# A change to a kernel

A Trainium2 kernel in raw Bass. Each change is traced through the code before it is run; then its result is given, and at the end why.

## The inputs

The reference program's inputs, by name, type and shape:

~~~text
x: float32 [3125, 128]
src: int32 [100000]
dst: int32 [100000]
edge_type_200: int32 [100000]
L0_gnn_rel_embed: float32 [200, 128]
L0_gnn_W_r1: float32 [128, 128]
L0_gnn_W_sl1: float32 [128, 128]
L0_gnn_W_el1: float32 [128, 128]
L0_gnn_W_r2: float32 [128, 128]
L0_gnn_W_sl2: float32 [128, 128]
L0_gnn_W_el2: float32 [128, 128]
L1_gnn_Wqk: float32 [128, 128]
L1_gnn_bqk: float32 [128]
L1_gnn_Wv: float32 [128, 128]
L1_gnn_bv: float32 [128]
L1_gnn_Wo: float32 [128, 128]
L1_gnn_bo: float32 [128]
L1_gnn_gamma: float32 [128]
L1_gnn_beta: float32 [128]
~~~

## The kernel

This version passes the check below. Parts that the changes do not touch are left out, as marked.

~~~python
from contextlib import ExitStack
import numpy as np
import concourse.bass as bass
from concourse import mybir
F32 = mybir.dt.float32
F16 = mybir.dt.float16
BF16 = mybir.dt.bfloat16
I32 = mybir.dt.int32
ALU = mybir.AluOpType
ACT = mybir.ActivationFunctionType
AX = mybir.AxisListType
N = 3125
E = 100000
D = 128
RELS = 200
NP = 125
NB = N // NP
TILES = E // NP
RH = 2
RL = RELS // RH
PL = NB + RH
EPS = 1e-5
SLOPE = (1.0 / 8.0 + 1.0 / 3.0) / 2.0
# ... lines 24 to 67 stand in the diff
    flat, counts, work, ident, ident_h = T["counts_flat"], T["counts"], T["work"], T["ident"], T["ident_h"]
# ... lines 69 to 178 stand in the diff
            def link(ins):
                steps[0] += 1
# ... lines 181 to 251 stand in the diff
            for b in range(8):
                pe.matmul(psum[:, b, :], zeros[:, 0:128], zeros, start=True, stop=True)
# ... lines 254 to 365 stand in the diff
    counts, work, small = T["counts"], T["work"], T["small"]
    def sem(name):
        return ctx.enter_context(nc.semaphore("c_" + name))
    P1 = places_of_layers(work)
    rel_parts, wr, ws, rel_f, ones_h = (P1[k] for k in ("rel_parts", "wr", "ws", "rel_f", "ones_h"))
    norm, iso, some = small[:, 0, :], small[:, 1, :], small[:, 2, :]
    at = HN_B
    def place(rows, cols, dt, size):
        nonlocal at
        v = view(work, at, rows, cols, dt)
        at += cols * size
        assert at <= PARTS_B + HN_B
        return v
    node_i, dest_i, type_i = (place(NP, TILES, I32, 4) for _ in range(3))
    node, dest, kind = (v.bitcast(F32) for v in (node_i, dest_i, type_i))
    ramp_i = place(NP, NP, I32, 4)
    ramp = ramp_i.bitcast(F32)
    hot_l = place(NP, NP, F32, 4)
    hot_r = place(NP, NP, F32, 4)
    zeros = place(NP, NP, F32, 4)
    top, bad, one = place(NP, 1, F32, 4), place(NP, 1, F32, 4), place(NP, 1, F32, 4)
    local = ExitStack()
    ps_deg = local.enter_context(nc.psum_tensor("c_deg", [128, 512], F32))
    ps_bad = local.enter_context(nc.psum_tensor("c_bad", [128, 512], F32))
    ps_cnt = local.enter_context(nc.psum_tensor("c_cnt", [128, 512], F32))
    wts, rel_step = T["wts1"], T["rel_step1"]
    ones_set, deg_done, deg_step, root_done, bad_ready, bad_sum, flagged = (
        sem(n) for n in ("ones_set", "deg_done", "deg_step", "root_done", "bad_ready", "bad_sum", "flagged"))
    edges_in, ramp_set, prep, hot, used, block_sum, block_out, again = (
        sem(n) for n in ("edges_in", "ramp_set", "prep", "hot", "used", "block_sum", "block_out", "again"))
    PLANES = ((0, NB, node, NP), (NB, PL, kind, RL))
    with nc.Block() as block:
        @block.sync
        def _(sp):
            sp.dma_start(rel_f, rel_embed.rearrange("(h p) f -> p h f", p=RL)).then_inc(wts, 16)
            sp.dma_start(wr, w_r).then_inc(wts, 16)
            sp.dma_start(ws[:, 0:D], w_sl).then_inc(wts, 16)
            sp.dma_start(ws[:, D:], w_el).then_inc(wts, 16)
            sp.wait_ge(flagged, 1)
            flag = sp.alloc_register("again_sp")
            sp.reg_load(flag, T["flag"][0:1, 0:1])
            with sp.If_ne(flag, 0):
                with nc.allow_non_contiguous_dma("the second path loads the edges one by one"):
                    for t, v in ((node_i, src), (dest_i, dst), (type_i, rel)):
                        sp.dma_start(t, v.rearrange("(t p) -> p t", p=NP)).then_inc(edges_in, 16)
        @block.gpsimd
        def _(pool):
            pool.wait_ge(flagged, 1)
            flag = pool.alloc_register("again_pool")
            pool.reg_load(flag, T["flag"][0:1, 0:1])
            with pool.If_ne(flag, 0):
                pool.iota(ramp_i, pattern=[[1, NP]], base=0, channel_multiplier=0).then_inc(ramp_set, 1)
        def degrees(pe, done):
            for j in range(NB):
                for h in range(RH):
                    last = pe.matmul(ps_deg[0:NP, j:j + 1], counts[0:RL, NB + h, j * NP:(j + 1) * NP], ones_h, start=h == 0, stop=h == RH - 1)
            last.then_inc(done, 1)
        @block.tensor
        def _(pe):
            pe.wait_ge(ones_set, 2)
            degrees(pe, deg_done)
            pe.wait_ge(bad_ready, 1)
            pe.matmul(ps_bad[0:1, 0:1], bad, one, start=True, stop=True).then_inc(bad_sum, 1)
            pe.wait_ge(flagged, 1)
            flag = pe.alloc_register("again_pe")
            pe.reg_load(flag, T["flag"][0:1, 0:1])
            with pe.If_ne(flag, 0):
                pe.wait_ge(prep, 5)
                for p0, p1, keys, rows in PLANES:
                    with pe.Fori(p0, p1) as j:
                        with pe.Fori(0, NB) as c:
                            out = ps_cnt[0:rows, 0:NP]
                            pe.wait_ge(block_out, j * NB + c + 1)
                            pe.matmul(out, zeros[:, 0:rows], zeros, start=True, stop=False)
                            with pe.Fori(1, TILES + 1) as t:
                                pe.wait_ge(hot, (j * NB + c) * TILES + t)
                                pe.matmul(out, hot_l[:, 0:rows], hot_r, start=False, stop=False).then_inc(used, 1)
                            pe.matmul(out, zeros[:, 0:rows], zeros, start=False, stop=True).then_inc(block_sum, 1)
                pe.wait_ge(block_out, PL * NB + 1)
                degrees(pe, again)
        def norms(dve):
            dve.tensor_scalar(iso, ps_deg[0:NP, 0:NB], 0.0, None, ALU.is_equal).then_inc(deg_step, 1)
            dve.tensor_scalar(some, ps_deg[0:NP, 0:NB], 0.0, None, ALU.is_gt).then_inc(deg_step, 1)
            dve.tensor_scalar(norm, ps_deg[0:NP, 0:NB], 1.0, None, ALU.max).then_inc(deg_step, 1)
        @block.scalar
        def _(act):
            act.wait_ge(deg_step, 3)
            act.activation(norm, norm, ACT.Sqrt).then_inc(root_done, 1)
            act.wait_ge(flagged, 1)
            flag = act.alloc_register("again_act")
            act.reg_load(flag, T["flag"][0:1, 0:1])
            with act.If_ne(flag, 0):
                act.wait_ge(deg_step, 7)
                act.activation(norm, norm, ACT.Sqrt).then_inc(root_done, 1)
        @block.vector
        def _(dve):
# ... lines 462 to 465 left out
            dve.tensor_reduce(top, ps_deg[0:NP, 0:NB], AX.X, ALU.max).then_inc(ones_set, 1)
            dve.wait_ge(ones_set, 3)
            dve.scalar_tensor_tensor(bad, top, float(MOST), T["outside"][:, :], ALU.is_ge, ALU.add).then_inc(bad_ready, 1)
            dve.wait_ge(root_done, 1)
            dve.reciprocal(norm, norm).then_inc(deg_step, 1)
            dve.wait_ge(bad_sum, 1)
            dve.tensor_scalar(T["flag"][:, :], ps_bad[0:1, 0:1], 0.0, None, ALU.is_gt).then_inc(flagged, 1)
            dve.wait_ge(wts, 16 * 4)
            for s in range(3):
                dve.tensor_copy(rel_parts[:, :, s, :], rel_f).then_inc(rel_step, 1)
                dve.wait_ge(rel_step, 2 * s + 1)
                dve.tensor_tensor(rel_f, rel_f, rel_parts[:, :, s, :], ALU.subtract).then_inc(rel_step, 1)
                dve.wait_ge(rel_step, 2 * s + 2)
            dve.wait_ge(flagged, 1)
            flag = dve.alloc_register("again_dve")
# ... lines 481 to 510 left out
def places_of_layers(work):
    at = 0
    found = {}
    def place(name, rows, cols, dt, size):
        nonlocal at
        found[name] = view(work, at, rows, cols, dt)
        at += cols * size
        assert at <= WORK
# ... lines 519 to 531 left out
LB = 2
PARTS_B = NB * 3 * D * 2
HN_B = NB * D * 4
def message_layer(nc, ctx, T, layer, w_r, w_sl, w_el, aux):
    counts, work, small, ident, ident_h = T["counts"], T["work"], T["small"], T["ident"], T["ident_h"]
    last_layer = layer == 2
    L = f"l{layer}_"
    def sem(name):
        return ctx.enter_context(nc.semaphore(L + name))
# ... lines 541 to 543 left out
    at = P1["end"]
    def place(rows, cols, dt, size):
        nonlocal at
        v = view(work, at, rows, cols, dt)
        at += cols * size
        assert at <= WORK
        return v
# ... lines 551 to 553 left out
    if last_layer:
# ... lines 555 to 559 left out
        mv = place(NP, LB * 2, F32, 4).rearrange("p (b k) -> p b k", k=2)
        rstd = place(NP, LB, F32, 4)
        mark = place(1, 1, F32, 4)
        power = place(NP, 1, F32, 4)
        power_set = sem("power_set")
        qk_t = hn
    norm, iso, some = small[:, 0, :], small[:, 1, :], small[:, 2, :]
    local = ExitStack()
    def ps(name, shape):
        return local.enter_context(nc.psum_tensor(L + name, shape, F32))
# ... lines 570 to 575 left out
    turned, turned_out, summed, summed_out = sem("turned"), sem("turned_out"), sem("summed"), sem("summed_out")
    self_done, agg_done, el_out, step, chunk_done = sem("self_done"), sem("agg_done"), sem("el_out"), sem("step"), sem("chunk_done")
    x_in, x2_ready, x2_out, h3_ready, h3_out = sem("x_in"), sem("x2_ready"), sem("x2_out"), sem("h3_ready"), sem("h3_out")
    var_done, root_done, h3_turned, h3_t_out, qk_done, qk_out = (sem(n) for n in ("var_done", "root_done", "h3_turned", "h3_t_out", "qk_done", "qk_out"))
    FULL = NB // LB
    with nc.Block() as block:
        @block.sync
        def _(sp):
            if last_layer:
# ... lines 585 to 589 left out
                def chunk(c, nb):
                    known = isinstance(c, int)
                    at, before, this = (v if known else sp.snap(v) for v in (c * (LB * NP), c * 16, c + 1))
                    rows = lambda v: v[bass.ds(at, nb * NP), :].rearrange("(b p) f -> p b f", p=NP)
# ... lines 594 to 608 left out
        def _(pool):
# ... lines 610 to 620 left out
        def _(pe):
            def own(c, nb):
                for b in range(nb):
                    for s in range(3):
# ... lines 625 to 628 left out
                        last = pe.matmul(ps_h[:, b * NP:(b + 1) * NP], lhs, ident_h[0:NP, 0:NP], start=s == 0, stop=s == 2)
                last.then_inc(turned, 1)
            def sums(c, nb, first=False):
                cols = bass.ds(c * (LB * NP), nb * NP)
# ... lines 633 to 637 left out
                for h in range(RH):
                    for s in range(3):
                        last = pe.matmul(ps_g[:, 0:nb * NP], rel_parts[:, h, s, :], counts[0:RL, NB + h, cols], start=False, stop=h == RH - 1 and s == 2)
                last.then_inc(summed, 1)
            def h3_turn(c, nb):
                pe.wait_ge(h3_ready, c + 1)
                for b in range(nb):
                    last = pe.transpose(ps_x[:, b * NP:(b + 1) * NP], xc[:, b, :], ident[0:NP, 0:NP])
# ... lines 646 to 706 left out
            def rows(c, nb):
                act.wait_ge(qk_done, c + 1)
                act.activation(qk_t[:, bass.ds(c * (LB * NP), nb * NP)], ps_q[:, 0:nb * NP], ACT.Identity, bias=bqk).then_inc(qk_out, 1)
# ... lines 710 to 731 left out
                def link(ins):
                    done[0] += 1
                    ins.then_inc(step, 1)
                    dve.wait_ge(step, c * per + done[0])
# ... lines 736 to 780 left out
AB = 4
CLIP = 5.0
def attention(nc, ctx, T, wv, bv, wo, bo, gamma, beta, x2, h3d, out):
    counts, work, small = T["counts"], T["work"], T["small"]
    def sem(name):
        return ctx.enter_context(nc.semaphore("a_" + name))
    at = 0
    def place(rows, cols):
        nonlocal at
        v = view(work, at, rows, cols, F32)
        at += cols * 4
        assert at <= WORK
        return v
    WIDE = AB * NP
# ... lines 795 to 797 left out
    ones, zero, power = place(NP, 1), place(NP, 1), place(NP, 1)
# ... lines 799 to 801 left out
    mv = place(NP, 2 * 2).rearrange("p (b k) -> p b k", k=2)
    rstd = place(NP, 2)
    mark = place(1, 1)
# ... lines 805 to 811 left out
    local = ExitStack()
# ... lines 813 to 818 left out
    n_done, hv_out, v_done, v_out, f_done, inv_step, step = (sem(n) for n in ("n_done", "hv_out", "v_done", "v_out", "f_done", "inv_step", "step"))
# ... lines 820 to 824 left out
    FIRST = (4, 15)
# ... lines 826 to 963 left out
            def take(c, nb):
                act.wait_ge(pv_done, (c + 1) * NB)
                act.copy(hv[:, 0:nb * NP], ps_o[:, 0:nb * NP]).then_inc(hv_out, 1)
# ... lines 967 to 1115 left out
def program(nc, x, src, dst, rel, rel_embed, w_r1, w_sl1, w_el1, w_r2, w_sl2, w_el2, wqk, bqk, wv, bv, wo, bo, gamma, beta, out):
    h_dram = nc.dram_tensor("h_nodes", (NP, NB * D), F32).ap()
    x2 = nc.dram_tensor("x_after_messages", (N, D), F32).ap()
    h3 = nc.dram_tensor("h_attention", (N, D), F32).ap()
    with ExitStack() as ctx:
        def sb(name, shape, dt):
            return ctx.enter_context(nc.sbuf_tensor(name, shape, dt))
        flat = sb("counts", [128, PL * NS], F16)
        T = {"counts_flat": flat, "counts": flat[:, :].rearrange("p (h d) -> p h d", d=NS),
             "work": sb("work", [128, WORK // 4], F32), "ident": sb("ident", [128, 128], F32),
             "ident_h": sb("ident_h", [128, 128], F16), "small": sb("small", [NP, 3, NB], F32), "outside": sb("outside", [NP, 1], F32),
             "flag": sb("flag", [1, 1], I32)}
        T["hn_in"] = [ctx.enter_context(nc.semaphore(f"hn_in{i}")) for i in range(5)]
        build_counts(nc, ctx, T, src, dst, rel, x, h_dram)
        T["wts1"] = ctx.enter_context(nc.semaphore("weights1_in"))
        T["rel_step1"] = ctx.enter_context(nc.semaphore("rel_step"))
# ... lines 1132 to 1137 left out
def kernel(**inputs):
# ... lines 1139 to 1142 left out
    for name in _INS:
        a = np.ascontiguousarray(inputs[name])
        arrays[f"in_{name}"] = a
        args.append(nc.dram_tensor(f"in_{name}", a.shape, mybir.dt.from_np(a.dtype), kind="ExternalInput").ap())
# ... lines 1147 to 1150 left out
~~~

## The check

Each version is built for the chip and then run in the instruction-level simulator with its race detector on. The run must end, and the outputs must be finite and agree with the reference within bounds. A version can fail by a data race, a semaphore race, a deadlock, NaN or inf, wrong values, a read of memory that it has not written, or a refusal by the build. The simulator fills memory that was never written with NaN and refuses most reads of bytes that still belong to an earlier tile.

## Change 1, to the kernel above

~~~diff
--- before.py
+++ after.py
@@ -24,44 +24,67 @@
 WORK = 41840
 ROUND = 1.5 * 2.0**23
 ROWS = 100
-GT = TILES // ROWS
-BT = 2 * GT
-LO = 126
+GT = 4
+RT = TILES // ROWS
+GROUPS = TILES // GT
 PAD = 19
 NS = N + PAD
-REGIONS = ((0, 24, 4, 18, (27,)), (24, 48, 6, 36, (14, 13)), (48, 68, 8, 50, (9, 9, 9)),
-           (68, 92, 10, 64, (7, 7, 7, 6)), (92, 100, 12, 72, (7, 7, 7, 6)))
-KEYS_AT = (24704, 21632, 14976, 17536, 20608)
-RING_END = 40064
+LO = 126
+LINES = ((0, 0), (15, -493), (32, -449), (50, -365))
+BATCHES = (tuple((4, w) for w in (2, 3, 3, 3, 4, 4, 4, 5, 5, 5, 5, 6, 6, 6, 7, 7, 7, 7, 8, 8))
+           + tuple((3, w) for w in (8, 9, 9, 9, 9, 10, 10, 10, 10, 11, 11, 11, 11, 11, 12, 12, 12, 12, 13, 13,
+                                    14, 14, 14, 14, 14, 14, 15, 15, 15, 16, 16, 16, 16, 16, 16, 17, 17, 17, 17, 17)))
+LONG = 20
+WM = BATCHES[-1][1]
+ONE_BANK = 95
+SPANS = (18, 36)
+FIRST = 4
 TAIL = 1844
-X_ROWS = 48
-WM = REGIONS[-1][2]
+X_GROUPS = 96
+def first_group(b):
+    return sum(n for n, _ in BATCHES[:b])
+def width(g):
+    b = 0
+    while first_group(b + 1) <= g:
+        b += 1
+    return BATCHES[b][1]
+def start(g, t):
+    a, b = LINES[t]
+    return max(0, round((2 * a * g + b) / 1024)) if t else 0
+def reach(g):
+    w = width(g)
+    assert all(start(g, t + 1) <= start(g, t) + w for t in range(GT - 1))
+    return start(g, GT - 1) + w
+assert all(reach(g) <= SPANS[g >= ONE_BANK] for g in range(GROUPS))
 def view(base, at, rows, cols, dt):
     size = {F32: 4, I32: 4, F16: 2, BF16: 2}[dt]
     v = base[0:rows, at // 4:(at + cols * size) // 4]
     return v if dt == F32 else v.bitcast(dt)
-def tile_bytes(w):
-    return (2 * LO + NB * w + RH * w) * 2
-def ring_half(work, region, half):
-    w = REGIONS[region][2]
-    at = half * (RING_END - BT * tile_bytes(w))
-    lo = view(work, at, NP, BT * 2 * LO + 2, F16)
-    at += BT * 2 * LO * 2
-    m = view(work, at, NP, BT * NB * w, F16).rearrange("p (t c) -> p t c", t=BT)
-    at += BT * NB * w * 2
-    r = view(work, at, NP, BT * RH * w, F16).rearrange("p (t c) -> p t c", t=BT)
+def one_hot_bytes(b):
+    n, w = BATCHES[b]
+    return n * GT * (2 * LO + (NB * w + w % 2) + RH * w) * 2
+HALF = tuple(max(one_hot_bytes(b) for b in range(len(BATCHES)) if b % 2 == 0 and (b < LONG) == early) for early in (True, False))
+KEYS = max(HALF[b >= LONG] + one_hot_bytes(b) - 16 * GT * first_group(b - 1) for b in range(1, len(BATCHES), 2))
+KEYS = -(-max(KEYS, HALF[1] - 16 * GT * first_group(LONG - 1)) // 16) * 16
+KEYS_END = KEYS + 16 * TILES
+def ring(work, b):
+    n, w = BATCHES[b]
+    tiles = n * GT
+    at = b % 2 * HALF[b >= LONG]
+    assert at + one_hot_bytes(b) <= KEYS + 16 * GT * first_group(max(b - 1, 0))
+    lo = view(work, at, NP, tiles * 2 * LO + 2, F16)
+    at += tiles * 2 * LO * 2
+    mw = NB * w + w % 2
+    m = view(work, at, NP, tiles * mw, F16).rearrange("p (t c) -> p t c", t=tiles)
+    at += tiles * mw * 2
+    r = view(work, at, NP, tiles * RH * w, F16).rearrange("p (t c) -> p t c", t=tiles)
     return lo, m, r
-def keys_of(work, region):
-    tiles = (REGIONS[region][1] - REGIONS[region][0]) * GT
-    lo = view(work, KEYS_AT[region], NP, tiles * 4, F16).rearrange("p (t k) -> p t k", k=4)
-    mr = view(work, KEYS_AT[region] + 8 * tiles, NP, tiles * 4, F16).rearrange("p (t k) -> p t k", k=4)
-    return lo, mr
-def banks_of(region):
-    h, found = 0, []
-    for i, n in enumerate(REGIONS[region][4]):
-        found.append((i, h, h + n))
-        h += n
-    return found
+def keys_of(work, b, count=1):
+    tiles = BATCHES[b][0] * GT
+    v = view(work, KEYS + 16 * GT * first_group(b), NP, count * tiles * 8, F16).rearrange("p (n a t k) -> p n a t k", n=count, a=2, k=4)
+    return v[:, :, 0], v[:, :, 1]
+def planes_of(g):
+    return ((0, 0, PL),) if g < ONE_BANK else ((0, 0, 14), (1, 14, PL))
 def within(nc, v, most):
     return nc.s_assert_within(v, 0, most, skip_runtime_bounds_check_because="the fields are clamped before they are packed")
 def build_counts(nc, ctx, T, src, dst, rel, x, h_dram):
@@ -69,110 +92,116 @@
     def sem(name):
         return ctx.enter_context(nc.semaphore(name))
     local = ExitStack()
-    psum = local.enter_context(nc.psum_tensor("window", [128, 8, 512], F32))
-    key_ps = psum.rearrange("p (k b) c -> p k (b c)", b=2).rearrange("p k (b c) -> p k b c", c=128)
+    psum = local.enter_context(nc.psum_tensor("sums", [128, 8, 512], F32))
+    key_ps = psum.rearrange("p (k b) c -> p k (b c)", b=2)
     def place(plane, at, rows, cols, dt):
         cells = cols * {F32: 2, I32: 2, F16: 1}[dt]
         v = flat[0:rows, plane * NS + at:plane * NS + at + cells]
         return v if dt == F16 else v.bitcast(dt)
-    edges = [place(5 + a, 100, ROWS, E // ROWS, I32) for a in range(3)]
-    dst_i, src_i, rel_i = edges
-    hi, t1, rh = (place(8 + a, 100, ROWS, E // ROWS, F32) for a in range(3))
-    key16 = [place(11 + k // 2, 100 + 1000 * (k % 2), ROWS, E // ROWS, F16) for k in range(4)]
-    loc = place(13, 100, ROWS, E // ROWS, F16)
-    iota_f = place(14, 100, 128, NB * WM, I32)
-    junk = place(15, 100, ROWS, E // ROWS, F32)
-    eight = [place(16, 100 + 16 * k, ROWS, GT, F32) for k in range(4)]
-    base, dlt, tb, nx = eight
-    shift, fields = (place(16, 200 + 16 * k, ROWS, GT, I32) for k in range(2))
-    words = place(16, 232, ROWS, 2, I32)
-    nxt_i = place(16, 236, ROWS, 1, I32)
-    gb, w_c, room_c, limit_c, nxt = (place(16, 240 + 2 * k, ROWS, 1, F32) for k in range(5))
-    bad = place(16, 260, ROWS, 4, F32)
+    EDGES = E // ROWS
+    dst_i, src_i, rel_i = (place(5 + a, 100, ROWS, EDGES, I32) for a in range(3))
+    hi, t1, rh = (place(8 + a, 100, ROWS, EDGES, F32) for a in range(3))
+    key16 = [place(11 + k // 2, 100 + EDGES * (k % 2), ROWS, EDGES, F16) for k in range(4)]
+    loc = place(13, 100, ROWS, EDGES, F16)
+    iota_f = place(14, 100, 128, NB * WM + WM % 2, I32)
+    junk = place(15, 100, ROWS, EDGES, F32)
     zeros = place(17, 100, 128, 512, F16)
+    small_at = 100
+    def tiny(cols, dt=F32):
+        nonlocal small_at
+        small_at += 2 * cols
+        return place(16, small_at - 2 * cols, ROWS, cols, dt)
+    base, tb, nx, starts = (tiny(RT) for _ in range(4))
+    group_i = tiny(RT, I32)
+    gb, after, room, limit, w_c = (tiny(2) for _ in range(5))
+    words, nxt_i = tiny(2, I32), tiny(1, I32)
+    bad = tiny(1 + 1 + 2 * RT + 2 + 1)
+    by_tile = lambda v: v.rearrange("p (h t) -> p h t", h=2)
+    over = lambda v: v[:, :, None].broadcast_to([ROWS, 2, GT])
     xs = [place(i, TAIL, NP, 5 * D, F32).rearrange("p (j f) -> p j f", f=D) for i in range(5)]
-    gone = [place(7 + i, 2200, NP, 5 * D, F16).rearrange("p (j f) -> p j f", f=D).bitcast(BF16) for i in range(5)]
-    total, minus_mean, square, rstd, shift_x = (place(6, 2200 + 2 * NB * k, NP, NB, F32) for k in range(5))
-    power = place(6, 2200 + 2 * NB * 5, NP, 1, F32)
-    iota_h = view(work, RING_END, NP, NB * WM, F16)
-    places = view(work, RING_END + NB * WM * 2, 1, 2 * ROWS, I32).rearrange("p (r k) -> p r k", k=2)
-    assert RING_END + NB * WM * 2 + 8 * ROWS <= WORK
+    stat = place(6, 2200, NP, NB * 6, F32).rearrange("p (j k) -> p j k", k=6)
+    mv = place(6, 2600, NP, NB * 2, F32).rearrange("p (j k) -> p j k", k=2)
+    rstd, shift_x = (place(7, 2200 + 2 * NB * k, NP, NB, F32) for k in range(2))
+    power, mark = place(7, 2400, NP, 1, F32), place(7, 2402, 1, 1, F32)
+    at = KEYS_END
+    iota_h = view(work, at, NP, NB * WM + WM % 2, F16)
+    at += (NB * WM + WM % 2) * 2
+    carry = view(work, at, 128, 2 * 28, F16).rearrange("p (s h) -> p s h", s=2)
+    at += 4 * 28
+    places = view(work, at, 1, GROUPS, I32)
+    assert at + 4 * GROUPS <= WORK, at + 4 * GROUPS
     hn = places_of_layers(work)["hn"]
     edges_in = [sem(f"edges_in{i}") for i in range(3)]
     next_in, words_in = sem("next_in"), sem("words_in")
-    zeros_set, consts, iota_done, next_set, limits = sem("zeros_set"), sem("consts"), sem("iota_done"), sem("next_set"), sem("limits")
+    zeros_set, consts, iota_done, next_set, tables_done = (sem(n) for n in ("zeros_set", "consts", "iota_done", "next_set", "tables_done"))
+    outside_set, carry_ready = sem("outside_set"), sem("carry_ready")
     prep, words_done, nat_done, turned = sem("prep"), sem("words_done"), sem("nat_done"), sem("turned")
-    first_keys, banks_free, later_keys = sem("first_keys"), sem("banks_free"), sem("later_keys")
+    first_keys, later_keys = sem("first_keys"), sem("later_keys")
     ring_ready, ring_free, summed, put = sem("ring_ready"), sem("ring_free"), sem("summed"), sem("put")
     x_in = [sem(f"x_in{i}") for i in range(5)]
-    sums_done, means_done, squares_done, scales_done, normed = (
-        sem(n) for n in ("sums_done", "means_done", "squares_done", "scales_done", "normed"))
+    stats_done, scales_done, normed = sem("stats_done"), sem("scales_done"), sem("normed")
     pool_step, power_set, h_out = sem("pool_step"), sem("power_set"), sem("h_out")
-    NORM = ((0, 0), (1, 0), (0, 1), (2, 0), (1, 1), (0, 2), (3, 0), (2, 1), (1, 2), (4, 0), (3, 1), (2, 2), (4, 1), (3, 2), (4, 2))
-    NORM_ROW = 8
+    STATS = (5, 8, 11, 14, 17)
+    SCALED = (32, 44, 56, 68, 80)
     with nc.Block() as block:
         @block.sync
         def _(sp):
             sp.dma_start(dst_i, dst.rearrange("(p c) -> p c", p=ROWS)).then_inc(edges_in[0], 16)
-            sp.dma_start(rel_i, rel.rearrange("(p c) -> p c", p=ROWS)).then_inc(edges_in[2], 16)
             sp.wait_ge(next_set, 1)
             with nc.allow_non_contiguous_dma("the first edge of each next row"):
                 sp.dma_start(nxt_i[0:ROWS - 1, :], dst.rearrange("(p c) -> p c", p=ROWS)[1:, 0:1]).then_inc(next_in, 16)
+            sp.dma_start(rel_i, rel.rearrange("(p c) -> p c", p=ROWS)).then_inc(edges_in[2], 16)
             for i in range(5):
                 sp.dma_start(xs[i], x.rearrange("(j p) f -> p j f", p=NP)[:, 5 * i:5 * i + 5, :]).then_inc(x_in[i], 16)
             for i in range(5):
                 sp.wait_ge(normed, 5 * (i + 1))
                 sp.dma_start(h_dram[:, 5 * D * i:5 * D * (i + 1)], xs[i].rearrange("p j f -> p (j f)")).then_inc(h_out, 16)
             sp.wait_ge(h_out, 16 * 5)
-            sp.wait_ge(ring_free, 2 + ROWS // 2 - 1)
+            sp.wait_ge(ring_free, len(BATCHES) - 1)
             for i in range(5):
                 sp.dma_start(hn[0:NP, 5 * D * i:5 * D * (i + 1)], h_dram[:, 5 * D * i:5 * D * (i + 1)]).then_inc(T["hn_in"][i], 16)
         @block.gpsimd
         def _(pool):
-            def by_row(tile, values):
-                pool.memset(tile, values[-1]).then_inc(pool_step, 1)
+            steps = [0]
+            def link(ins):
                 steps[0] += 1
-                for region in range(len(REGIONS) - 2, -1, -1):
-                    pool.wait_ge(pool_step, steps[0])
-                    ins = pool.affine_select(out=tile, in_=tile, compare_op=ALU.is_ge, fill=values[region], base=-REGIONS[region][1],
-                                             pattern=[[0, 1]], channel_multiplier=1)
-                    ins.then_inc(pool_step, 1)
-                    steps[0] += 1
+                ins.then_inc(pool_step, 1)
                 pool.wait_ge(pool_step, steps[0])
-            steps = [0]
+            def by_group(tile, values):
+                link(pool.memset(tile, values[-1][1]))
+                for (_, v), (g, _) in reversed(list(zip(values, values[1:]))):
+                    link(pool.affine_select(out=tile, in_=tile, compare_op=ALU.is_ge, fill=float(v), base=-g,
+                                            pattern=[[1, 2]], channel_multiplier=2))
             pool.memset(zeros, 0.0).then_inc(zeros_set, 1)
             pool.memset(nxt_i, N - 1).then_inc(next_set, 1)
-            last = float(N + PAD - REGIONS[-1][3])
-            by_row(limit_c, [float(TAIL - REGIONS[1][3])] * 2 + [last] * 3)
-            by_row(room_c, [float(r[3] - r[2]) for r in REGIONS])
-            by_row(w_c, [float(r[2]) for r in REGIONS])
-            for k, s in enumerate((0, 12, 18, 24, 0, 6, 12, 18)):
-                pool.memset(shift[:, k:k + 1], s).then_inc(limits, 1)
-            pool.iota(iota_f, pattern=[[1, NB * WM]], base=0, channel_multiplier=0).then_inc(iota_done, 1)
+            link(pool.iota(group_i, pattern=[[1, 2], [0, GT]], base=0, channel_multiplier=2))
+            link(pool.tensor_copy(nx, group_i))
+            for t, (a, b) in enumerate(LINES):
+                link(pool.tensor_scalar(by_tile(starts)[:, :, t], by_tile(nx)[:, :, t], a / 512, b / 1024, ALU.mult, ALU.add))
+            link(pool.tensor_scalar(starts, starts, ROUND, -ROUND, ALU.add, ALU.add))
+            link(pool.tensor_scalar(starts, starts, 0.0, None, ALU.max))
+            by_group(limit, [(0, float(TAIL - SPANS[1])), (X_GROUPS, float(N + PAD - SPANS[1]))])
+            by_group(room, [(0, float(SPANS[0] - 1)), (ONE_BANK, float(SPANS[1] - 1))])
+            widths = [(first_group(b), float(w)) for b, (_, w) in enumerate(BATCHES) if b == 0 or w != BATCHES[b - 1][1]]
+            by_group(w_c, widths)
+            pool.memset(power, -0.5).then_inc(tables_done, 1)
+            pool.iota(iota_f, pattern=[[1, NB * WM + WM % 2]], base=0, channel_multiplier=0).then_inc(iota_done, 1)
+            pool.memset(ident_h[:, :], 0.0).then_inc(consts, 1)
             pool.memset(ident[:, :], 0.0).then_inc(consts, 1)
-            pool.memset(ident_h[:, :], 0.0).then_inc(consts, 1)
             pool.wait_ge(consts, 2)
             for m in (ident_h, ident):
                 pool.affine_select(out=m[:, :], in_=m[:, :], compare_op=ALU.not_equal, fill=1.0, base=0,
                                    pattern=[[-1, 128]], channel_multiplier=1).then_inc(consts, 1)
-            pool.memset(T["outside"][:, :], 0.0).then_inc(ring_free, 2)
-            pool.memset(counts[:, :, 0:1], 0.0).then_inc(put, 4)
-            pool.memset(power, -0.5).then_inc(power_set, 1)
-            pool.wait_ge(power_set, 1)
-            def link(ins):
-                steps[0] += 1
-                ins.then_inc(pool_step, 1)
-                pool.wait_ge(pool_step, steps[0])
-            for i, phase in NORM:
+            pool.memset(carry[:, 0, :], 0.0).then_inc(carry_ready, 1)
+            pool.memset(T["outside"][:, :], 0.0).then_inc(outside_set, 1)
+            pool.wait_ge(tables_done, 1)
+            for i in range(5):
                 v = slice(5 * i, 5 * i + 5)
-                if phase == 0:
-                    pool.wait_ge(sums_done, i + 1)
-                    pool.tensor_scalar(minus_mean[:, v], total[:, v], -1.0 / D, None, ALU.mult).then_inc(means_done, 1)
-                if phase == 1:
-                    pool.wait_ge(squares_done, i + 1)
-                    link(pool.tensor_scalar(square[:, v], square[:, v], 1.0 / D, EPS, ALU.mult, ALU.add))
-                    link(pool.tensor_tensor(rstd[:, v], square[:, v], power.broadcast_to([NP, 5]), ALU.pow))
-                    pool.tensor_tensor(shift_x[:, v], minus_mean[:, v], rstd[:, v], ALU.mult).then_inc(scales_done, 1)
+                pool.wait_ge(stats_done, 5 * (i + 1))
+                link(pool.tensor_scalar(rstd[:, v], mv[:, v, 1], EPS, None, ALU.add))
+                link(pool.tensor_tensor(rstd[:, v], rstd[:, v], power.broadcast_to([NP, 5]), ALU.pow))
+                link(pool.tensor_tensor(shift_x[:, v], mv[:, v, 0], rstd[:, v], ALU.mult))
+                pool.tensor_scalar(shift_x[:, v], shift_x[:, v], -1.0, None, ALU.mult).then_inc(scales_done, 1)
         @block.vector
         def _(dve):
             steps = [0]
@@ -181,71 +210,88 @@
                 ins.then_inc(prep, 1)
                 dve.wait_ge(prep, steps[0])
             tiles = lambda v: v.rearrange("p (t c) -> p t c", c=NP)
-            dve.wait_ge(iota_done, 1)
-            dve.tensor_copy(iota_h, iota_f[0:NP, :])
+            halves = lambda v, h: v[:, h * EDGES // 2:(h + 1) * EDGES // 2]
             dve.wait_ge(edges_in[0], 16)
             link(dve.tensor_copy(base, tiles(dst_i)[:, :, 0]))
-            dve.wait_ge(limits, GT)
-            link(dve.tensor_scalar(gb, base[:, 0:1], limit_c, None, ALU.min))
-            link(dve.tensor_scalar(dlt, base, gb, room_c, ALU.subtract, ALU.min))
-            link(dve.tensor_scalar(dlt, dlt, 0.0, None, ALU.max))
-            link(dve.tensor_scalar(tb, dlt, gb, None, ALU.add))
-            link(dve.tensor_copy(fields, dlt))
-            link(dve.tensor_copy(fields[:, 0:1], gb))
-            link(dve.tensor_tensor(fields, fields, shift, ALU.logical_shift_left))
-            pair = fields.rearrange("p (a b) -> p a b", a=2)
-            link(dve.tensor_tensor(pair[:, :, 0:2], pair[:, :, 0:2], pair[:, :, 2:4], ALU.bitwise_or))
-            dve.tensor_tensor(words, pair[:, :, 0], pair[:, :, 1], ALU.bitwise_or).then_inc(words_done, 1)
-            link(dve.tensor_tensor(tiles(loc), tiles(dst_i), tb[:, :, None].broadcast_to([ROWS, GT, NP]), ALU.subtract))
+            dve.wait_ge(tables_done, 1)
+            link(dve.tensor_tensor(gb, by_tile(base)[:, :, 0], limit, ALU.min))
+            link(dve.tensor_tensor(by_tile(tb), by_tile(starts), over(gb), ALU.add))
+            dve.wait_ge(next_in, 16)
+            link(dve.tensor_copy(after[:, 0:1], gb[:, 1:2]))
+            link(dve.tensor_copy(after[:, 1:2], nxt_i))
+            link(dve.tensor_tensor(after, after, gb, ALU.subtract))
+            link(dve.tensor_tensor(after, after, room, ALU.min))
+            link(dve.tensor_scalar(after, after, 0.0, None, ALU.max))
+            dve.scalar_tensor_tensor(words, after, 4096.0, gb, ALU.mult, ALU.add).then_inc(words_done, 1)
+            link(dve.tensor_tensor(tiles(loc), tiles(dst_i), tb[:, :, None].broadcast_to([ROWS, RT, NP]), ALU.subtract))
             dve.wait_ge(edges_in[1], 16)
             link(dve.tensor_scalar(t1, src_i, float(-(NP // 2)), 1.0 / NP, ALU.add, ALU.mult))
             link(dve.tensor_scalar(hi, t1, ROUND, -ROUND, ALU.add, ALU.add))
             dve.scalar_tensor_tensor(key16[0], hi, float(-NP), src_i, ALU.mult, ALU.add).then_inc(nat_done, 1)
-            dve.scalar_tensor_tensor(key16[1], hi, w_c, loc, ALU.mult, ALU.add).then_inc(nat_done, 1)
+            for h in range(2):
+                last = dve.scalar_tensor_tensor(halves(key16[1], h), halves(hi, h), w_c[:, h:h + 1], halves(loc, h), ALU.mult, ALU.add)
+            last.then_inc(nat_done, 1)
             dve.wait_ge(edges_in[2], 16)
             link(dve.tensor_scalar(rh, rel_i, float(RL), None, ALU.is_ge))
             dve.scalar_tensor_tensor(key16[2], rh, float(-RL), rel_i, ALU.mult, ALU.add).then_inc(nat_done, 1)
-            dve.scalar_tensor_tensor(key16[3], rh, w_c, loc, ALU.mult, ALU.add).then_inc(nat_done, 1)
-            link(dve.scalar_tensor_tensor(junk[:, 1:], dst_i[:, 1:], 0.0, dst_i[:, :-1], ALU.add, ALU.is_lt))
-            link(dve.tensor_reduce(bad[:, 0:1], junk[:, 1:], AX.X, ALU.max))
-            dve.wait_ge(next_in, 16)
-            link(dve.tensor_copy(nx[:, 0:GT - 1], base[:, 1:]))
-            link(dve.tensor_copy(nx[:, GT - 1:], nxt_i))
-            link(dve.tensor_scalar(bad[:, 1:2], dst_i[:, E // ROWS - 1:], nx[:, GT - 1:], None, ALU.is_gt))
-            link(dve.tensor_tensor(nx, nx, tb, ALU.subtract))
-            link(dve.tensor_scalar(nx, nx, w_c, None, ALU.is_ge))
-            link(dve.tensor_reduce(bad[:, 2:3], nx, AX.X, ALU.max))
-            link(dve.tensor_scalar(bad[:, 3:4], base[:, 0:1], limit_c, None, ALU.is_gt))
-            link(dve.tensor_scalar(junk[0:1, 0:1], base[0:1, 0:1], 0.0, None, ALU.is_gt))
-            link(dve.tensor_tensor(bad[0:1, 3:4], bad[0:1, 3:4], junk[0:1, 0:1], ALU.add))
-            dve.wait_ge(ring_free, 1)
-            link(dve.tensor_reduce(T["outside"][0:ROWS, :], bad, AX.X, ALU.add))
-            first = REGIONS[0][1]
-            for k in range(2):
-                dve.wait_ge(turned, 2 * k + 1)
-                key = keys_of(work, 0)[0][:, :, 2 * k:2 * k + 2].rearrange("p (r b) k -> p b r k", b=GT)
-                dve.tensor_copy(key, key_ps[0:NP, 2 * k, :, 0:first, None].broadcast_to([NP, GT, first, 2])).then_inc(first_keys, 1)
-            dve.wait_ge(first_keys, 4)
-            for region, (r0, r1, w, wg, _) in enumerate(REGIONS):
-                if region:
-                    dve.wait_ge(later_keys, 16)
-                    dve.wait_ge(ring_ready, r0 // 2)
-                key_lo, key_mr = keys_of(work, region)
-                with dve.Fori(0, (r1 - r0) // 4) as it:
-                    for half in range(2):
-                        lo, m, r = ring_half(work, region, half)
-                        dve.wait_ge(ring_free, it * 2 + (r0 // 2 + half + 1))
-                        t0 = it * (2 * BT) + half * BT
-                        kl = key_lo[:, bass.ds(t0, BT), :].rearrange("p t (k two) -> p (t k) two", two=2)
-                        dve.tensor_tensor(lo[:, 0:BT * 2 * LO].rearrange("p (t c two) -> p t c two", c=LO // 2, two=2),
-                                          iota_h[:, None, 0:LO].rearrange("p o (c two) -> p o c two", two=2).broadcast_to([NP, 2 * BT, LO // 2, 2]),
-                                          kl[:, :, None, :].broadcast_to([NP, 2 * BT, LO // 2, 2]), ALU.is_equal)
-                        for k, out, n in ((0, m, NB * w), (1, r, RH * w)):
-                            key = key_mr[:, bass.ds(t0, BT), None, 2 * k:2 * k + 2]
-                            last = dve.tensor_tensor(out.rearrange("p t (c two) -> p t c two", two=2),
-                                                     iota_h[:, None, 0:n].rearrange("p o (c two) -> p o c two", two=2).broadcast_to([NP, BT, n // 2, 2]),
-                                                     key.broadcast_to([NP, BT, n // 2, 2]), ALU.is_equal)
-                        last.then_inc(ring_ready, 1)
+            for h in range(2):
+                last = dve.scalar_tensor_tensor(halves(key16[3], h), halves(rh, h), w_c[:, h:h + 1], halves(loc, h), ALU.mult, ALU.add)
+            last.then_inc(nat_done, 1)
+            dve.wait_ge(iota_done, 1)
+            dve.tensor_copy(iota_h, iota_f[0:NP, :])
+            def take_first(k):
+                n = FIRST * BATCHES[0][0] * GT
+                dve.wait_ge(turned, k + 1)
+                dve.tensor_copy(keys_of(work, 0, FIRST)[k % 2][:, :, :, k // 2 * 2:k // 2 * 2 + 2],
+                                key_ps[0:NP, k, 0:n].rearrange("p (n t) -> p n t", n=FIRST)[:, :, :, None].broadcast_to([NP, FIRST, n // FIRST, 2])
+                                ).then_inc(first_keys, 1)
+            take_first(0)
+            take_first(2)
+            def checks():
+                link(dve.scalar_tensor_tensor(junk[:, 1:], dst_i[:, 1:], 0.0, dst_i[:, :-1], ALU.add, ALU.is_lt))
+                link(dve.tensor_reduce(bad[:, 0:1], junk[:, 1:], AX.X, ALU.max))
+                link(dve.tensor_copy(nx[:, 0:RT - 1], base[:, 1:]))
+                link(dve.tensor_copy(nx[:, RT - 1:], nxt_i))
+                link(dve.tensor_scalar(bad[:, 1:2], dst_i[:, EDGES - 1:], nx[:, RT - 1:], None, ALU.is_gt))
+                link(dve.tensor_tensor(nx, nx, tb, ALU.subtract))
+                link(dve.tensor_tensor(by_tile(bad[:, 2:2 + RT]), by_tile(nx), over(w_c), ALU.is_ge))
+                link(dve.tensor_tensor(bad[:, 2 + RT:2 + 2 * RT], base, tb, ALU.is_lt))
+                link(dve.tensor_tensor(bad[:, 2 + 2 * RT:4 + 2 * RT], by_tile(base)[:, :, 0], limit, ALU.is_gt))
+                link(dve.memset(bad[:, 4 + 2 * RT:], 0.0))
+                link(dve.tensor_scalar(bad[0:1, 4 + 2 * RT:], base[0:1, 0:1], 0.0, None, ALU.is_gt))
+                dve.wait_ge(outside_set, 1)
+                dve.tensor_reduce(T["outside"][0:ROWS, :], bad, AX.X, ALU.max)
+            def statistics(i):
+                dve.wait_ge(x_in[i], 16)
+                for j in range(5 * i, 5 * i + 5):
+                    last = dve.bn_stats(stat[:, j, :], xs[i][:, j - 5 * i, :])
+                link(last)
+                dve.tensor_copy(mark, stat[0:1, 5 * i, 0:1])
+                for j in range(5 * i, 5 * i + 5):
+                    dve.bn_aggr(mv[:, j, :], stat[:, j, :]).then_inc(stats_done, 1)
+            for b, (n, w) in enumerate(BATCHES):
+                if b == 0:
+                    dve.wait_ge(first_keys, 4)
+                if b == FIRST:
+                    dve.wait_ge(later_keys, 12)
+                if b > 1:
+                    dve.wait_ge(ring_free, b - 1)
+                    dve.wait_ge(ring_ready, b - 1)
+                lo, m, r = ring(work, b)
+                t = n * GT
+                key_lo, key_mr = (v[:, 0] for v in keys_of(work, b))
+                dve.tensor_tensor(lo[:, 0:t * 2 * LO].rearrange("p (t c two) -> p t c two", c=LO // 2, two=2),
+                                  iota_h[:, None, 0:LO].rearrange("p o (c two) -> p o c two", two=2).broadcast_to([NP, 2 * t, LO // 2, 2]),
+                                  key_lo.rearrange("p t (k two) -> p (t k) two", two=2)[:, :, None, :].broadcast_to([NP, 2 * t, LO // 2, 2]), ALU.is_equal)
+                for k, out, c in ((0, m, NB * w + w % 2), (1, r, RH * w)):
+                    last = dve.tensor_tensor(out.rearrange("p t (c two) -> p t c two", two=2),
+                                             iota_h[:, None, 0:c].rearrange("p o (c two) -> p o c two", two=2).broadcast_to([NP, t, c // 2, 2]),
+                                             key_mr[:, :, None, 2 * k:2 * k + 2].broadcast_to([NP, t, c // 2, 2]), ALU.is_equal)
+                last.then_inc(ring_ready, 1)
+                if b == 2:
+                    checks()
+                if b in STATS:
+                    statistics(STATS.index(b))
         @block.tensor
         def _(pe):
             pe.wait_ge(zeros_set, 1)
@@ -254,112 +300,88 @@
             pe.wait_ge(consts, 4)
             for k in range(4):
                 pe.wait_ge(nat_done, k + 1)
-                for b in range(GT):
-                    last = pe.matmul(key_ps[0:NP, k, b, 0:ROWS], key16[k][:, b * NP:(b + 1) * NP], ident_h[0:ROWS, 0:ROWS], start=True, stop=True)
+                out = key_ps[0:NP, k, :].rearrange("p (r t) -> p r t", t=RT)
+                for t in range(RT):
+                    for r0, r1 in ((0, 64), (64, ROWS)):
+                        last = pe.matmul(out[:, r0:r1, t], key16[k][:, t * NP:(t + 1) * NP], ident_h[0:ROWS, r0:r1], start=True, stop=True)
                 last.then_inc(turned, 1)
-            regs = [pe.alloc_register(f"place{k}") for k in range(8)]
-            pe.wait_ge(words_in, 16)
-            pe.wait_ge(banks_free, 2)
-            for region, (r0, r1, w, wg, _) in enumerate(REGIONS):
-                if region == 1:
-                    pe.wait_ge(later_keys, 16)
-                with pe.Fori(0, (r1 - r0) // 4) as it:
-                    pe.reg_load(regs, places[0:1, bass.ds(it * 4 + r0, 4), :])
-                    for half in range(2):
-                        lo, m, r = ring_half(work, region, half)
-                        pe.wait_ge(ring_ready, it * 2 + (r0 // 2 + half + 1))
-                        for g in range(2):
-                            q = 2 * half + g
-                            top = (1 << 30) - 1
-                            v0, v1 = (pe.snap(x, donate=True, min_val=0, max_val=top) for x in regs[2 * q:2 * q + 2])
-                            at0 = within(nc, v0 & 4095, N + PAD - wg)
-                            pe.wait_ge(put, it * 8 + 2 * (r0 + q + 1))
-                            for t in range(GT):
-                                k = g * GT + t
-                                if t:
-                                    v, s = (v0, 6 + 6 * t) if t < 4 else (v1, 6 * (t - 4))
-                                    d0 = bass.ds(within(nc, (v >> s) & 63 if s else v & 63, wg - w), w)
-                                else:
-                                    d0 = slice(0, w)
-                                for i, h0, h1 in banks_of(region):
-                                    win = psum[:, 4 * g + i, 0:(h1 - h0) * wg].rearrange("p (h d) -> p h d", d=wg)
-                                    n = min(h1, NB) - h0
-                                    pe.matmul(win[:, 0:n, d0], lo[:, k * 2 * LO:k * 2 * LO + 128],
-                                              m[:, k, h0 * w:(h0 + n) * w].rearrange("p (h d) -> p h d", d=w),
-                                              start=t == 0, stop=False, skip_group_check=True)
-                                last = pe.matmul(win[:, n:, d0], lo[:, (2 * k + 1) * LO:(2 * k + 1) * LO + 128],
-                                                 r[:, k, :].rearrange("p (h d) -> p h d", d=w), start=False, stop=False, skip_group_check=True)
-                            if g:
-                                last.then_inc(ring_free, 1)
-                            pe.wait_ge(put, it * 8 + 2 * (r0 + q + 2))
-                            for i, h0, h1 in banks_of(region):
-                                win = psum[:, 4 * g + i, 0:(h1 - h0) * wg].rearrange("p (h d) -> p h d", d=wg)
-                                last = pe.matmul(win[:, :, 0:1], ident_h[:, :], counts[:, h0:h1, bass.ds(at0, 1)],
-                                                 start=False, stop=True, skip_group_check=True)
-                            last.then_inc(summed, 1)
+            for b, (n, w) in enumerate(BATCHES):
+                lo, m, r = ring(work, b)
+                pe.wait_ge(ring_ready, b + 1)
+                for q in range(n):
+                    g = first_group(b) + q
+                    if g < 4:
+                        pe.wait_ge(later_keys, 3 * (g + 1))
+                    else:
+                        pe.wait_ge(put, 2 * (g - 3))
+                    span = SPANS[g >= ONE_BANK]
+                    wins = [(psum[:, 2 * (g % 4) + i, 0:(h1 - h0) * span].rearrange("p (h d) -> p h d", d=span), h0, h1) for i, h0, h1 in planes_of(g)]
+                    for t in range(GT):
+                        k = q * GT + t
+                        cols = slice(start(g, t), start(g, t) + w)
+                        for win, h0, h1 in wins:
+                            c = min(h1, NB) - h0
+                            pe.matmul(win[:, 0:c, cols], lo[:, k * 2 * LO:k * 2 * LO + 128],
+                                      m[:, k, h0 * w:(h0 + c) * w].rearrange("p (h d) -> p h d", d=w), start=t == 0, stop=False, skip_group_check=True)
+                        last = pe.matmul(win[:, c:, cols], lo[:, (2 * k + 1) * LO:(2 * k + 1) * LO + 128],
+                                         r[:, k, :].rearrange("p (h d) -> p h d", d=w), start=False, stop=False, skip_group_check=True)
+                    if q == n - 1:
+                        last.then_inc(ring_free, 1)
+                    pe.wait_ge(carry_ready, g + 1)
+                    for win, h0, h1 in wins:
+                        last = pe.matmul(win[:, :, 0:1], ident_h[:, :], carry[:, g % 2, h0:h1, None], start=False, stop=True, skip_group_check=True)
+                    last.then_inc(summed, 1)
         @block.scalar
         def _(act):
             act.dma_start(src_i, src.rearrange("(p c) -> p c", p=ROWS)).then_inc(edges_in[1], 16)
             act.wait_ge(words_done, 1)
-            act.dma_start(places.rearrange("o r k -> o (r k)"), words).then_inc(words_in, 16)
-            def take_key(k, region):
-                r0, r1 = REGIONS[region][:2]
-                out = keys_of(work, region)[k % 2][:, :, k // 2 * 2:k // 2 * 2 + 2].rearrange("p (r b) k -> p b r k", b=GT)
-                return act.copy(out, key_ps[0:NP, k, :, r0:r1, None].broadcast_to([NP, GT, r1 - r0, 2]))
+            act.dma_start(places, words).then_inc(words_in, 16)
+            def take(k, b, count, done):
+                t = BATCHES[b][0] * GT
+                t0 = GT * first_group(b)
+                act.copy(keys_of(work, b, count)[k % 2][:, :, :, k // 2 * 2:k // 2 * 2 + 2],
+                         key_ps[0:NP, k, t0:t0 + count * t].rearrange("p (n t) -> p n t", n=count)[:, :, :, None].broadcast_to([NP, count, t, 2])
+                         ).then_inc(done, 1)
             for k in (1, 3):
                 act.wait_ge(turned, k + 1)
-                take_key(k, 0).then_inc(first_keys, 1)
+                take(k, 0, FIRST, first_keys)
             act.wait_ge(first_keys, 4)
-            for k in (0, 2, 1, 3):
-                for region in range(1, len(REGIONS)):
-                    ins = take_key(k, region)
-                    ins.then_inc(later_keys, 1)
-                if k % 2 == 0:
-                    act.wait_ge(later_keys, (k // 2 + 1) * (len(REGIONS) - 1))
-                    act.nop().then_inc(banks_free, 1)
-            def norm(i, phase, blocks):
-                if blocks[0] == 0:
-                    act.wait_ge((x_in[i], means_done, scales_done)[phase], (16, i + 1, i + 1)[phase])
-                for b in blocks:
-                    j = slice(5 * i + b, 5 * i + b + 1)
-                    if phase == 0:
-                        last = act.activation(xs[i][:, b, :], xs[i][:, b, :], ACT.Copy, accum_out=total[:, j])
-                    if phase == 1:
-                        last = act.activation(gone[i][:, b, :], xs[i][:, b, :], ACT.Square, bias=minus_mean[:, j], accum_out=square[:, j])
-                    if phase == 2:
-                        act.activation(xs[i][:, b, :], xs[i][:, b, :], ACT.Relu, bias=shift_x[:, j], scale=rstd[:, j]).then_inc(normed, 1)
-                if phase < 2 and blocks[-1] == 4:
-                    last.then_inc((sums_done, squares_done)[phase], 1)
-            def drain(region, g, at0):
-                wg, per = REGIONS[region][3:5]
-                n = per[0]
-                wide = per.count(n)
-                for b, k, h in ((0, wide, n), (wide, 1, per[-1])):
-                    if b == 0 or wide < len(per):
-                        out = counts[:, b * n:b * n + k * h, bass.ds(at0, wg)].rearrange("p (b h) d -> p b h d", b=k)
-                        win = psum[:, 4 * g + b:4 * g + b + k, 0:h * wg].rearrange("p b (h d) -> p b h d", d=wg)
-                        act.copy(out, win).then_inc(put, 1 if wide < len(per) else 2)
-            regs = [act.alloc_register(f"start{k}") for k in range(4)]
+            for k in range(4):
+                take(k, FIRST, LONG - FIRST, later_keys)
+                take(k, LONG, 16, later_keys)
+                take(k, LONG + 16, len(BATCHES) - LONG - 16, later_keys)
             act.wait_ge(words_in, 16)
-            def rows(region, row):
-                act.reg_load(regs, places[0:1, bass.ds(row, 4), 0:1])
-                for q in range(4):
-                    word = act.snap(regs[q], min_val=0, max_val=(1 << 30) - 1)
-                    at0 = within(nc, word & 4095, N + PAD - REGIONS[region][3])
-                    act.wait_ge(summed, row + (q + 1))
-                    drain(region, q % 2, at0)
-                    if isinstance(row, int) and NORM_ROW <= row + q < NORM_ROW + 2 * len(NORM):
-                        n, part = divmod(row + q - NORM_ROW, 2)
-                        norm(*NORM[n], ((0, 1, 2), (3, 4))[part])
-            for region, (r0, r1, w, wg, _) in enumerate(REGIONS):
-                if r1 <= X_ROWS:
-                    for row in range(r0, r1, 4):
-                        rows(region, row)
-                else:
-                    if r0 == X_ROWS:
-                        act.wait_ge(h_out, 16 * 5)
-                    with act.Fori(0, (r1 - r0) // 4) as it:
-                        rows(region, act.snap(it * 4 + r0))
+            CHUNK = 20
+            for g in range(GROUPS):
+                if g % CHUNK == 0:
+                    regs = [act.alloc_register(f"place{g + k}") for k in range(CHUNK)]
+                    act.reg_load(regs, places[0:1, g:g + CHUNK])
+                span = SPANS[g >= ONE_BANK]
+                word = act.snap(regs[g % CHUNK], donate=True, min_val=0, max_val=SPANS[1] * 4096 + 4095)
+                at0 = within(nc, word & 4095, N + PAD - SPANS[1])
+                step = within(nc, word >> 12, span - 1)
+                buf = psum[:, 2 * (g % 4):2 * (g % 4) + 2, :]
+                if g == X_GROUPS:
+                    act.wait_ge(h_out, 16 * 5)
+                act.wait_ge(summed, g + 1)
+                if g + 1 < GROUPS:
+                    slot = carry[:, (g + 1) % 2, :]
+                    if g < ONE_BANK:
+                        act.copy(slot[:, 0:PL, None], buf[:, 0, 0:PL * span].rearrange("p (h d) -> p h d", d=span)[:, :, bass.ds(step, 1)]).then_inc(carry_ready, 1)
+                    else:
+                        act.copy(slot.rearrange("p (b h) -> p b h", b=2)[:, :, :, None],
+                                 buf[:, :, 0:14 * span].rearrange("p b (h d) -> p b h d", d=span)[:, :, :, bass.ds(step, 1)]).then_inc(carry_ready, 1)
+                c = reach(g)
+                for i, h0, h1 in planes_of(g):
+                    act.copy(counts[:, h0:h1, bass.ds(at0, c)], buf[:, i, 0:(h1 - h0) * span].rearrange("p (h d) -> p h d", d=span)[:, :, 0:c]
+                             ).then_inc(put, 2 if g < ONE_BANK else 1)
+                for i, first in enumerate(SCALED):
+                    if first <= g < first + 5:
+                        j = g - first
+                        if j == 0:
+                            act.wait_ge(scales_done, i + 1)
+                        v = slice(5 * i + j, 5 * i + j + 1)
+                        act.activation(xs[i][:, j, :], xs[i][:, j, :], ACT.Relu, bias=shift_x[:, v], scale=rstd[:, v]).then_inc(normed, 1)
     local.close()
 MOST = 2048
 def check_counts(nc, ctx, T, src, dst, rel, rel_embed, w_r, w_sl, w_el):
~~~

### Trace

1. Hunks in order.
 - Constants: `REGIONS`, `ring_half` and `banks_of` give way to `BATCHES`, `LINES`, `HALF`, `KEYS`, `ring`, `keys_of` and `planes_of`, which change the layout of `work`.
 - Places: new `tiny` fields in plane 16; `stat`/`mv` in plane 6; `rstd`/`shift_x`/`power`/`mark` in plane 7; `carry` and `places` at the end of `work`.
 - Sync: the `rel` load moves, and the `hn` wait becomes `ring_free` 59.
 - Pool: tables by group, then the scales.
 - Vector: words, keys, one-hots per batch, checks at batch 2, `bn_stats`.
 - Tensor: key turns strided over two banks; static windows; a carry matmul.
 - Scalar: keys in three pieces, a register per group, carry copy, drain, Relu.

2. Counts. The first part has 20 batches of 4 (80 groups), the second 40 of 3 (120). The total is 200 = 800/4, in 60 batches. `take` pieces for `FIRST`=4 cover tiles 0..64, then 64..320, 320..512, 512..800. None crosses column 512, the bank edge. This closes.

3. Space in `work`. `HALF[0]` (b=18, w=8) is 16·468·2 = 14976. `HALF[1]` (b=58, w=17) is 12·712·2 = 17088. For `KEYS`, b=1 gives 25664, b=7 gives 14976+12416−1536 = 25856, b=19 gives 25344, b=21 gives 23872, b=59 gives 21760. `KEYS` is 25856 and `KEYS_END` 38656. `iota_h` takes 852 bytes to 39508, `carry` 112 to 39620, `places` 800 to 40420, below 41840.

4. Does a ring overwrite keys or a ring still in use? `ring(b)` ends before the keys of batch b−1. The older keys were read by batches up to b−2, and `dve.wait_ge(ring_ready, b - 1)` means those are complete. `ring_free` b−1 means PE finished batches 0..b−2. At the change of halves, b=20 uses 0..11232 while b=19 holds 14976..29952; b=21 starts at 17088 after b=19 is free. Rings 0..3 stay clear of later keys, and b=4 waits `later_keys` 12.

5. `hn` load. `ring_free` 59 leaves only batch 59, at 17088..34176. The place of `hn` is in left-out lines; `at = HN_B` in the check function points to bytes 0..12800. No conflict is shown.

6. Key turn. `out[:, r0:r1, t]` with r<64 lies in bank 2k, the rest in 2k+1, so each matmul stays in one bank. Every one has `start=True`, and the Trainium skill's PSUM page says only bits are cleared, so earlier columns keep their data. Column 8r+t is the tile number, as `take` expects. Vector reads k=0 and 2 after `turned` 1 and 3, Scalar k=1 and 3. Later takes wait `first_keys` 4, so two readers never share a bank. PE's g=0..3 waits `later_keys` 3, 6, 9, 12 for exactly banks 2g, 2g+1.

7. Is `iota_h` read too early by Vector? Its copy has no increment, but `take_first` follows it and the wait for `first_keys` 4 needs both Vector increments. Queue order on VectorE is strict FIFO in the skill, and those increments come from later instructions. This closes, as does the own read of the first keys.

8. Windows. One bank: 27·18 = 486. Two banks: 14·36 = 504. The t=0 matmul with `start` clears the bank; the `r` matmul finds clear bits and overwrites; later tiles add on overlap and overwrite elsewhere. Starts for g=199 are 0, 5, 12, 19, reach 36; for g=94 the last start is 9, w=9, reach 18. The asserts hold there and every column up to reach is covered. `lo` reads 128 columns, running two into `m`, which is already written.

9. Window reuse. `put` grows by 2 per group (2 once, or 1+1 from g=95). At g=4 the wait is 2 (group 0); at g=95 it is 184 (group 91); at g=199 it is 392 (group 195). The carry copy precedes the drain on ScalarE's FIFO, so `put` covers it.

10. Carry. Pool sets slot 0 and raises `carry_ready` to 1; Scalar raises it to g+2 only after `summed` g+1, which follows PE's earlier wait. No foreign increment can meet a wait. Slot (g+1)%2 was last read by group g−1, finished by then. Column `step` below reach follows from the check `nx - tb >= w`, otherwise the flag recomputes. For g≥95 the copy also takes a 28th plane, bank columns 468..504, which the window does not write. The initial zero matmuls wrote them, so they are finite, and PE reads only `h0:h1` up to 27.

11. Words. `after`·4096 + `gb` stays below 2^24, exact in fp32. `room` is span−1, matching `within(nc, word >> 12, span - 1)`. `limit` 1808 keeps groups below 96 under `TAIL` 1844; 3108+36 = 3144 = `NS`. Pool's `starts` uses a/512 and b/1024 with the `ROUND` pair, agreeing with Python's half-even `round`.

12. Counts over temporaries. Temporaries sit from column 100 in planes 5..17. Checks at b=2 still read them while Scalar may drain groups 0..11. Do these overlap? Each group's step is below its reach, at most 4 there, so 12 groups end below column 48 unless the data start elsewhere. Batch 3's `ring_ready` follows the checks, ordering all later drains. `stat`, `mv`, `rstd` at 2200+ are last used at g=84, before columns past 1844 open at g=96.

13. Norm. `xs` is read by `bn_stats`, then scaled after `scales_done`, chained through `stats_done`. Statistics at batches 5, 8, 11, 14, 17 precede groups 32, 44, 56, 68, 80 (batches 8, 11, 14, 17, 20), so Scalar's wait cannot block Vector. g=96 waits `h_out` 80, met after g=84. No cycle appears.

14. Checks. `bad` columns 0, 1, 2..9, 10..17, 18..19, 20 are all written in 100 rows; `outside` is zeroed by Pool before `outside_set`. Pool's own chain depends on nothing later until `stats_done`. All widths in the one-hot operations are even.

15. Registers. Ten chunks of 20 `alloc_register` calls make 200 on Scalar, each passed on by `snap(..., donate=True)`. Whether donated registers return is the builder's behaviour, not printed; no refusal can be derived. Other uses of removed names in left-out lines cannot be judged.

16. Weighing: no ordering, space or value fault was found. The riskiest new access is the carry column read from PSUM and its return through the identity matmul; `pe.wait_ge(carry_ready, g + 1)` with `act.wait_ge(summed, g + 1)` closes it. The residual risk is the register supply (a refusal), then the stale 28th plane. The forecast is a pass.

Verdict before the run: it passes the check (chance of passing: 75 in 100).

### Result

The version failed with a data race.

~~~text
RaceCondition: Single-core race (core 0)
WRITE(counts) without proper synchronization with prior op WRITE(counts) which is Activation instruction #18, but this WRITE is only synchronized with Activation instructions through #17.
Prior Instruction I-3554 : ACT TensorCopy out=[dt.float16@counts_set:R[Activation_tmp_3559][[84888, 128], [3144, 27], [1, 2]]] in=[dt.float32@sums_set:[[4096, 128], [18, 27], [1, 2]]]  update:S[put]+=2
Current Instruction I-3571 : ACT TensorCopy out=[dt.float16@counts_set:R[Activation_tmp_3576][[84888, 128], [3144, 27], [1, 2]]] in=[dt.float32@sums_set+1024:[[4096, 128], [18, 27], [1, 2]]]  update:S[put]+=2
~~~

## Why change 1 failed

Another version passed the same check. Against the failing version:

~~~diff
--- before.py
+++ after.py
@@ -372,6 +372,8 @@
                         act.copy(slot.rearrange("p (b h) -> p b h", b=2)[:, :, :, None],
                                  buf[:, :, 0:14 * span].rearrange("p b (h d) -> p b h d", d=span)[:, :, :, bass.ds(step, 1)]).then_inc(carry_ready, 1)
                 c = reach(g)
+                if g:
+                    act.wait_ge(put, 2 * g)
                 for i, h0, h1 in planes_of(g):
                     act.copy(counts[:, h0:h1, bass.ds(at0, c)], buf[:, i, 0:(h1 - h0) * span].rearrange("p (h d) -> p h d", d=span)[:, :, 0:c]
                              ).then_inc(put, 2 if g < ONE_BANK else 1)
~~~

Each group's drain, `act.copy(counts[:, h0:h1, bass.ds(at0, c)], ...)`, overwrites the tail of the previous group's window. The next window starts `step` columns on, with `step` held between 0 and span−1, and the carry lets the later write replace the shared column.

The message names the drains of groups 0 (`sums_set`) and 1 (`sums_set+1024`, two banks on).

At g=1 ScalarE has waited for `summed` 2. PE raised that after `later_keys` 6 and `carry_ready` 2. The carry copy of group 0 gives `carry_ready` 2 and stands before the drain of group 0. For g<4 PE reads no `put`, and later only `2 * (g - 3)`, so nothing orders drain g−1 before drain g. "Through #17" is likely that carry copy, and #18 the drain.

The deciding rule is the message's: off TensorE, an overlapping write needs synchronization with the earlier one (a wait or an explicit drain) even on one engine, here ScalarE.

The kernel before the change had it: PE waited `put` for the previous row's drain before its carry matmul on `counts`, and `summed` passed that on.

`if g:` / `act.wait_ge(put, 2 * g)` waits for all earlier drains, each group adding 2. It cures the order.

For a chip this is unclear: the Trainium skill gives ScalarE strict FIFO issue.

The trace in hindsight. No step compared one drain with the next. Step 12, "Counts over temporaries", tested the drains against the scratch fields only. Step 10 followed the carry and noted `carry_ready`, but did not ask what the removed PE wait, `pe.wait_ge(put, it * 8 + 2 * (r0 + q + 2))`, had also ordered.

Step 9 spoke of `put` for window reuse alone and leaned on "ScalarE's FIFO", which is issue order. Its own figures showed the gap: the wait at g=4 is 2, that is group 0, three drains behind.

In the printed code, `step` against `c = reach(g)` gives the overlap, and the carry copy standing before the drain shows that `carry_ready` cannot cover it.

Step 7 leaned partly on FIFO for a same-engine read, which by the skill's VectorE warning is not enough alone. Its other ground, the wait for `first_keys` 4 behind later instructions, is the one that serves. The passing version keeps those lines.

Step 16 was wrong to conclude that no ordering fault stood: it closed the carry path alone. It then ranked the register supply as the main residual risk; no refusal came.

To carry over. When a carry through memory is replaced by one through a small buffer, list every pair of accesses that the removed wait ordered, overlapping writes of one engine among them, and find a completion wait for each.
